# A change to a kernel

A Trainium2 kernel in raw Bass. Each change is traced through the code before it is run; then its result is given, and at the end why.

## The inputs

The reference program's inputs, by name, type and shape:

~~~text
x: float32 [8, 128, 256]
ctx_2048: float32 [8, 128, 256]
g_xattn: float32 [1]
g_ffn: float32 [1]
L0_xattn_ssm_kernel: float32 [16, 256]
L0_xattn_D: float32 [16]
L0_ffn_w_gate_up: float32 [2048, 256]
L0_ffn_w_proj: float32 [256, 1024]
~~~

## The kernel

This version passes the check below. Parts that the changes do not touch are left out, as marked.

~~~python
from contextlib import ExitStack
import concourse.bass as bass
from concourse import mybir
ALU = mybir.AluOpType
ACT = mybir.ActivationFunctionType
AX = mybir.AxisListType
F32 = mybir.dt.float32
F16 = mybir.dt.float16
BF16 = mybir.dt.bfloat16
RMAX = bass.bass_isa.ReduceOp.max
P = 128
B, D_MODEL, L = 8, 128, 256
H, HD = 16, 8
HID = 1024
LN_EPS = 1e-5
RMS_EPS = 2.0 ** -23
NB = 4
LB = L // P
UNITS = H * LB * NB
HU = LB * NB
WRAP = 12
PAIRS = 36
ROWS_A, ROWS_B = 5, 3
WIDE = 16
HG = 4
MB = HID // P
W_ORDER = (0, 2, 1, 3)
R = HID // P
GROUP = 64
CW = 512
CHUNKS = 2 * HID // CW
TOK = NB * P
def flamingo_layer(nc, x, ctx_in, g_xattn, g_ffn, w_turned, d_skip, w_gu, w_proj, out):
    ctx = ExitStack()
    with ctx:
        def sb(name, shape, dt):
            return ctx.enter_context(nc.sbuf_tensor(name, shape, dt))
        def sem(name):
            return ctx.enter_context(nc.semaphore(name))
        def view(buf, offset, *dims):
            row = 1
            for n in buf.shape[1:]:
                row *= n
            return bass.AP(tensor=buf, offset=offset, ap=[[row, P], *[list(d) for d in dims]])
# ... lines 45 to 48 left out
        toep = sb("toep", [P, H, L], F32)
        k_t = [sb(f"k_t{i}", [P, UNITS * WRAP], F32) for i in range(2)]
        q_t = [sb(f"q_t{i}", [P, UNITS * WRAP], F32) for i in range(2)]
        kv = [sb(f"kv{i}", [P, UNITS * PAIRS], F32) for i in range(2)]
        prod_a = sb("prod_a", [P, HU, ROWS_A, H * HD], F32)
        prod_b = sb("prod_b", [P, 2 * HG * HU * ROWS_B * WIDE], F32)
        fold_b = sb("fold_b", [P, HG * HU * WIDE], F32)
        sum_b = sb("sum_b", [P, HU, H * HD], F32)
# ... lines 57 to 62 left out
        w_scale = sb("w_scale", [P, CHUNKS, LB * CW], BF16)
        w_half = sb("w_half", [P, LB * CW], BF16)
        w_val = sb("w_val", [P, LB * CW], BF16)
        wp_abs = sb("wp_abs", [P, R, L], BF16)
        wp_sgn = sb("wp_sgn", [P, R, L], BF16)
        wp_scale = sb("wp_scale", [P, L], BF16)
# ... lines 69 to 71 left out
        anti = sb("anti", [P, P], F32)
        ones_col = sb("ones_col", [P, 2], F32)
        ones64 = sb("ones64", [P, P], BF16)
        ones8 = sb("ones8", [P, P], BF16)
        pick = sb("pick", [P, 2], BF16)
        d_row = sb("d_row", [P, H], F32)
# ... lines 78 to 83 left out
        minus_half = sb("minus_half", [P, NB], F32)
        s_max = sb("s_max", [P, 4], F32)
        h_scale = sb("h_scale", [P, 4], F32)
        ms = sb("ms", [P, 2 * NB], F32)
        ms_r = sb("ms_r", [P, 2 * NB], F32)
        coef = sb("coef", [P, 2 * NB], F32)
        h_val = sb("h_val", [P, 2, TOK], F32)
        d_eye = kv[1][:, 0:HG * P].rearrange("p (h m) -> p h m", h=HG)
        xt = [k_t[i][:, 0:1024].bitcast(F16).rearrange("p (s d t) -> p s d t", s=2, d=LB) for i in range(2)]
        h_hi = kv[0][:, 0:2048].bitcast(F16).rearrange("p (m t) -> p m t", m=MB)
        h_lo = kv[0][:, 2048:4096].bitcast(F16).rearrange("p (m t) -> p m t", m=MB)
        silu = w_nat[:, 0].rearrange("p r l -> p (r l)").bitcast(F32).rearrange("p (n t) -> p n t", n=2)
        h_sq = w_nat[:, 1].rearrange("p r l -> p (r l)").bitcast(F32).rearrange("p (n t) -> p n t", n=2)
        h_acc = wp_nat[:, 0, :].bitcast(F32)
        ps = ctx.enter_context(nc.psum_tensor("ps", [P, 8, 512], F32))
        TP, YB, GU = 0, 2, 4
        ld_ctx = [sem(f"ld_ctx{i}") for i in range(2)]
        ld_x = [sem(f"ld_x{i}") for i in range(2)]
        ld_t = [sem(f"ld_t{g}") for g in range(H // HG)]
        ld_small = sem("ld_small")
        ld_w = [sem(f"ld_w{n}") for n in range(3)]
        ident_ready = sem("ident_ready")
        consts_ready = sem("consts_ready")
        sel_ready = sem("sel_ready")
        b_zeroed = sem("b_zeroed")
        pool_step = sem("pool_step")
        dve_step = sem("dve_step")
        diag_ready = sem("diag_ready")
        var_ready = sem("var_ready")
        rstd_ready = sem("rstd_ready")
        norm_ready = sem("norm_ready")
        tp_written = sem("tp_written")
        tp_read = sem("tp_read")
        k_ready = [sem(f"k_ready{i}") for i in range(2)]
        q_ready = [sem(f"q_ready{i}") for i in range(2)]
        kv_ready = [sem(f"kv_ready{i}") for i in range(2)]
        y_ready = sem("y_ready")
        y_used = sem("y_used")
        sumb_ready = sem("sumb_ready")
        sum_ready = sem("sum_ready")
        scale_ready = sem("scale_ready")
        clip_ready = sem("clip_ready")
        wq_ready = sem("wq_ready")
        wpq_ready = sem("wpq_ready")
        smax_psum = sem("smax_psum")
        smax_col = sem("smax_col")
# ... lines 130 to 132 left out
        red_ready = sem("red_ready")
# ... lines 134 to 140 left out
        h_ready = sem("h_ready")
# ... lines 142 to 151 left out
        USE_K = (0, 6)
        USE_Q = (2, 8)
        USE_W = {0: 4, 2: 5, 1: 10, 3: 11}
        USE_WP = 12
        N_USES = USE_WP + 2
        ADDS = MB - 1
        def pair_products(eng, i, g):
            n = HG * HU
            k0, o0 = g * n * WRAP, g * n * PAIRS
            eng.tensor_tensor(view(kv[i], o0, (PAIRS, n), (HD, 4), (1, HD)),
                              view(k_t[i], k0, (WRAP, n), (0, 4), (1, HD)),
                              view(k_t[i], k0, (WRAP, n), (1, 4), (1, HD)), ALU.mult)
            eng.tensor_tensor(view(kv[i], o0 + 4 * HD, (PAIRS, n), (1, 4)),
                              view(k_t[i], k0, (WRAP, n), (1, 4)),
                              view(k_t[i], k0 + 4, (WRAP, n), (1, 4)), ALU.mult).then_inc(kv_ready[i], 1)
        def turned_x(i, part, n):
            return xt[i][:, part, :, 2 * P * n:2 * P * (n + 1)].rearrange("p d (b t) -> p b d t", b=2)
        def low_part(eng, i, m):
            n = MB * i + m
            eng.wait_ge(hhi_ready, n + 1)
            eng.tensor_tensor(h_lo[:, m, :], h_val[:, n % 2, :], h_hi[:, m, :], ALU.subtract)\
               .then_inc(hlo_ready[i], 1)
        block = ctx.enter_context(nc.Block())
        @block.sync
        def _(sp):
            def halves(t, i):
                return t[NB * i:NB * (i + 1)].rearrange("b p l -> p b l")
            def load_toeplitz(g):
                src = bass.AP(tensor=w_turned.tensor, offset=HG * g * (P + L), ap=[[1, P], [P + L, HG], [1, L]])
                sp.dma_start(toep[:, HG * g:HG * (g + 1), :], src).then_inc(ld_t[g], 16)
            sp.dma_start(c_nat[:, 0:NB, :], halves(ctx_in, 0)).then_inc(ld_ctx[0], 16)
            sp.dma_start(x_nat[:, 0:NB, :], halves(x, 0)).then_inc(ld_x[0], 16)
            load_toeplitz(0)
            load_toeplitz(1)
            load_toeplitz(2)
            load_toeplitz(3)
            sp.dma_start(c_nat[:, NB:B, :], halves(ctx_in, 1)).then_inc(ld_ctx[1], 16)
            sp.dma_start(x_nat[:, NB:B, :], halves(x, 1)).then_inc(ld_x[1], 16)
            for tb in range(B):
                sp.wait_ge(y_out, tb + 1)
                sp.dma_start(out[tb], x1[:, tb, :]).then_inc(stored, 16)
            sp.wait_ge(stored, 16 * B)
        @block.gpsimd
        def _(pool):
            steps = [0]
            def link(ins):
                steps[0] += 1
                ins.then_inc(pool_step, 1)
                pool.wait_ge(pool_step, steps[0])
            def inv_sqrt(k, n):
                pool.wait_ge(var_ready, n + 1)
                c = k if isinstance(k, slice) else slice(NB * k, NB * (k + 1))
                nc.gpsimd.tensor_tensor(rstd[:, c], var_eps[:, c], minus_half[:, 0:c.stop - c.start], ALU.pow)\
                    .then_inc(rstd_ready, 1)
            def diagonal(g):
                if g == 0:
                    pool.wait_ge(ld_small, 48)
                eye = view(anti, 0, (0, HG), (1, P))
                if g >= 1:
                    pool.wait_ge(diag_ready, g)
                link(nc.gpsimd.tensor_tensor(d_eye, eye, view(d_row, HG * g, (1, HG), (0, P)), ALU.mult))
                pool.wait_ge(ld_t[g], 16)
                t = toep[:, HG * g:HG * (g + 1), P:2 * P]
                nc.gpsimd.tensor_tensor(t, t, d_eye, ALU.add).then_inc(diag_ready, 1)
            def sum_rows_b(i, g):
                n = H // HG * i + g
                pool.wait_ge(y_used, HG * (n + 1))
                if i == 1 and g == 0:
                    pool.wait_ge(red_ready, NB)
                units = HG * HU
                row = [view(prod_b, n % 2 * units * ROWS_B * WIDE + r * WIDE, (ROWS_B * WIDE, units), (1, HD + 3))
                       for r in range(ROWS_B)]
                if n >= 1:
                    pool.wait_ge(sumb_ready, n)
                total = view(fold_b, 0, (WIDE, units), (1, HD + 3))
                link(nc.gpsimd.tensor_tensor(total, row[0], row[1], ALU.add))
                link(nc.gpsimd.tensor_tensor(total, total, row[2], ALU.add))
                nc.gpsimd.tensor_tensor(view(sum_b, HG * HD * g, (HD, HG), (H * HD, HU), (1, HD)),
                                        view(fold_b, 0, (HU * WIDE, HG), (WIDE, HU), (1, HD)),
                                        view(fold_b, HD, (HU * WIDE, HG), (WIDE, HU), (1, HD)),
                                        ALU.add).then_inc(sumb_ready, 1)
            def add_squares(i, m):
                n = MB * i + m
                pool.wait_ge(hsq_ready, n + 1)
                if i == 1 and m == 1:
                    pool.wait_ge(ssq_ready, 1)
                if m >= 2:
                    pool.wait_ge(hacc_ready, ADDS * i + m - 1)
                first = h_sq[:, 0, :] if m == 1 else h_acc
                nc.gpsimd.tensor_tensor(h_acc, first, h_sq[:, m % 2, :], ALU.add).then_inc(hacc_ready, 1)
            def coefs(i):
                pool.wait_ge(ms_ready, i + 1)
                if i == 0:
                    pool.wait_ge(tanh_ready, 1)
                c = slice(NB * i, NB * (i + 1))
                link(nc.gpsimd.tensor_tensor(ms_r[:, c], ms[:, c], minus_half[:], ALU.pow))
                nc.gpsimd.tensor_tensor(coef[:, c], ms_r[:, c], view(g_tanh, 1, (0, NB)), ALU.mult)\
                    .then_inc(coef_ready, 1)
            link(nc.gpsimd.memset(ident[:], 0.0))
            nc.gpsimd.affine_select(out=ident[:], in_=ident[:], compare_op=ALU.not_equal, fill=1.0, base=0,
                                    pattern=[[-1, P]], channel_multiplier=1).then_inc(ident_ready, 1)
            link(nc.gpsimd.memset(anti[:], 0.0))
            link(nc.gpsimd.affine_select(out=anti[:], in_=anti[:], compare_op=ALU.not_equal, fill=1.0, base=1 - P,
                                         pattern=[[1, P]], channel_multiplier=1))
            link(nc.gpsimd.memset(minus_half[:], -0.5))
            inv_sqrt(0, 0)
            diagonal(0)
            nc.gpsimd.memset(ones_col[:], 1.0)
            for n in range(2):
                pool.dma_start(w_nat[:, n, :, :], w_gu[HID * n:HID * (n + 1)].rearrange("(p r) l -> p r l", r=R))\
                    .then_inc(ld_w[n], 16)
            pool.dma_start(wp_nat[:], w_proj.rearrange("(t p) n -> p t n", p=P)).then_inc(ld_w[2], 16)
            nc.gpsimd.memset(fold_b[:], 0.0)
            nc.gpsimd.memset(prod_b[:], 0.0).then_inc(b_zeroed, 1)
            diagonal(1)
            diagonal(2)
            diagonal(3)
            link(nc.gpsimd.memset(ones8[:], 1.0))
            per = GROUP // R
            link(nc.gpsimd.affine_select(out=ones8[:], in_=ones8[:], compare_op=ALU.is_ge, fill=0.0, base=0,
                                         pattern=[[-per, P // per], [0, per]], channel_multiplier=1))
            nc.gpsimd.affine_select(out=ones8[:], in_=ones8[:], compare_op=ALU.is_ge, fill=0.0, base=per - 1,
                                    pattern=[[per, P // per], [0, per]],
                                    channel_multiplier=-1).then_inc(consts_ready, 1)
            inv_sqrt(1, 1)
            sum_rows_b(0, 0)
            pool.wait_ge(diag_ready, H // HG)
            pool.wait_ge(k_ready[1], 1)
            pair_products(nc.gpsimd, 1, 0)
            sum_rows_b(0, 1)
            pair_products(nc.gpsimd, 1, 1)
            sum_rows_b(0, 2)
            pair_products(nc.gpsimd, 1, 2)
            sum_rows_b(0, 3)
            pool.wait_ge(smax_col, 1)
            nc.gpsimd.partition_all_reduce(s_max[:, 1:2], s_max[:, 0:1], P, RMAX).then_inc(smax_all, 1)
            inv_sqrt(slice(2 * NB, 2 * NB + 2), 2)
            inv_sqrt(slice(2 * NB + 2, 3 * NB), 3)
            pair_products(nc.gpsimd, 1, 3)
            for m in range(MB):
                low_part(pool, 0, m)
                if m >= 1:
                    add_squares(0, m)
                if m % 2 == 1:
                    sum_rows_b(1, m // 2)
            inv_sqrt(slice(3 * NB, 3 * NB + 2), 4)
            inv_sqrt(slice(3 * NB + 2, 4 * NB), 5)
            coefs(0)
            for m in range(1, MB):
                add_squares(1, m)
            coefs(1)
        @block.scalar
        def _(act):
            act.dma_start(d_row[:], bass.AP(tensor=d_skip.tensor, offset=0, ap=[[0, P], [1, H]])).then_inc(ld_small, 16)
            for n, g in enumerate((g_xattn, g_ffn)):
                act.dma_start(g_raw[:, n:n + 1], bass.AP(tensor=g.tensor, offset=0, ap=[[0, P], [1, 1]]))\
                   .then_inc(ld_small, 16)
            act.wait_ge(ld_small, 48)
            nc.scalar.activation(g_tanh[:], g_raw[:], ACT.Tanh).then_inc(tanh_ready, 1)
            steps = [0]
            def evac_heads(dst, use, ready):
                for n in range(2):
                    act.wait_ge(tp_written, use + n + 1)
                    for lb in range(LB):
                        ins = nc.scalar.copy(
                            view(dst, lb * NB * WRAP + 2 * n * WRAP, (WRAP, 2), (HU * WRAP, H), (1, HD)),
                            view(ps, (TP + n) * 512 + lb * 256, (P, 2), (HD, H), (1, HD)))
                    ins.then_inc(tp_read, 1)
                act.wait_ge(tp_read, use + 2)
                nc.scalar.copy(view(dst, HD, (WRAP, UNITS), (1, 4)),
                               view(dst, 0, (WRAP, UNITS), (1, 4))).then_inc(ready, 1)
            def evac_w(use, a, s):
                act.wait_ge(tp_written, use + 1)
                bank = ps[:, TP + use % 2, :].bitcast(BF16)
                nc.scalar.activation(a, bank, ACT.Abs)
                nc.scalar.activation(s, bank, ACT.Sign).then_inc(tp_read, 1)
            def evac_scale(k):
                act.wait_ge(sum_ready, k + 1)
                bank = GU + 2 * (k % 2)
                nc.scalar.mul(w_scale[:, W_ORDER[k], :], view(ps, bank * 512, (1, LB * CW)), 1.0 / GROUP)\
                    .then_inc(scale_ready, 1)
            evac_heads(k_t[0], USE_K[0], k_ready[0])
            evac_heads(q_t[0], USE_Q[0], q_ready[0])
# ... lines 335 to 342 left out
            evac_scale(2)
            evac_scale(3)
            for n in range(2):
                r = slice(n * R // 2, (n + 1) * R // 2)
                evac_w(USE_WP + n, wp_abs[:, r, :], wp_sgn[:, r, :])
            act.wait_ge(sum_ready, CHUNKS + 1)
            nc.scalar.mul(wp_scale[:], ps[:, GU, 0:L], 1.0 / GROUP).then_inc(scale_ready, 1)
            def x_high(i):
                for n in range(2):
                    act.wait_ge(xt_psum, 2 * i + n + 1)
                    nc.scalar.copy(turned_x(i, 0, n), view(ps, (TP + n) * 512, (256, 2), (P, LB), (1, P)))\
                       .then_inc(xhi_ready, 1)
            def gate_silu(i, m):
                n = MB * i + m
                act.wait_ge(gate_ready, n + 1)
                if n >= 2:
                    act.wait_ge(h_ready, n - 1)
                nc.scalar.activation(silu[:, n % 2, :], ps[:, GU + 2 * (n % 2), :], ACT.Silu).then_inc(silu_ready, 1)
            def parts_of_h(i, m):
                n = MB * i + m
                act.wait_ge(h_ready, n + 1)
                if i == 1 and m == 0:
                    act.wait_ge(o_ready, NB)
                nc.scalar.copy(h_hi[:, m, :], h_val[:, n % 2, :]).then_inc(hhi_ready, 1)
                if m >= 2:
                    act.wait_ge(hacc_ready, ADDS * i + max(1, m - 2))
                elif i == 1:
                    act.wait_ge(hacc_ready, ADDS)
                nc.scalar.square(h_sq[:, m % 2, :], h_val[:, n % 2, :]).then_inc(hsq_ready, 1)
# ... lines 372 to 379 left out
        def _(dve):
            steps = [0]
            def link(ins):
                steps[0] += 1
                ins.then_inc(dve_step, 1)
                dve.wait_ge(dve_step, steps[0])
            def norm_stats(src, k, i, bs):
                for b in bs:
                    last = nc.vector.bn_stats(stats[:, NB * k + b, :], src[:, NB * i + b, :])
                link(last)
                for b in bs:
                    last = nc.vector.bn_aggr(mv[:, NB * k + b, :], stats[:, NB * k + b, :])
                link(last)
                c = slice(NB * k + bs[0], NB * k + bs[-1] + 1)
                nc.vector.tensor_scalar(var_eps[:, c], mv[:, c, 1], LN_EPS, None, ALU.add).then_inc(var_ready, 1)
            def normalise(src, k, i, bs, turned):
                for b in bs:
                    o = (NB * i + b) * L
                    dst = view(n_nat, o + P - 1, (P, LB), (-1, P)) if turned else view(n_nat, o, (P, LB), (1, P))
                    nc.vector.tensor_scalar(dst, view(src, o, (P, LB), (1, P)), mv[:, NB * k + b, 0:1],
                                            rstd[:, NB * k + b:NB * k + b + 1],
                                            ALU.subtract, ALU.mult).then_inc(norm_ready, 1)
            def products(i, h):
                n = H * i + h
                dve.wait_ge(y_ready, n + 1)
                y0, q0 = (YB + n % 2) * 512, h * HU * WRAP
                a0, b0 = h * HD, h % (2 * HG) * HU * ROWS_B * WIDE
                if n >= 2 * HG and h % HG == 0:
                    dve.wait_ge(sumb_ready, n // HG - 1)
                if n == H:
                    dve.wait_ge(red_ready, NB)
                nc.vector.tensor_tensor(view(prod_a, a0, (ROWS_A * P, HU), (P, 4), (1, HD)),
                                        view(ps, y0, (PAIRS, HU), (HD, 4), (1, HD)),
                                        view(q_t[i], q0, (WRAP, HU), (1, 4), (1, HD)), ALU.mult)
                nc.vector.tensor_tensor(view(prod_a, a0 + 4 * P, (ROWS_A * P, HU), (4, 2), (1, 4)),
                                        view(ps, y0 + 4 * HD, (PAIRS, HU), (0, 2), (1, 4)),
                                        view(q_t[i], q0 + 4, (WRAP, HU), (4, 2), (1, 4)), ALU.mult)
                nc.vector.tensor_tensor(view(prod_b, b0 + 1, (ROWS_B * WIDE, HU), (WIDE + 1, ROWS_B), (1, HD)),
                                        view(ps, y0 + HD, (PAIRS, HU), (HD, ROWS_B), (1, HD)),
                                        view(q_t[i], q0, (WRAP, HU), (0, ROWS_B), (1, HD)),
                                        ALU.mult).then_inc(y_used, 1)
            def clip(k):
                s = w_scale[:, W_ORDER[k], :]
                dve.wait_ge(scale_ready, k + 1)
                nc.vector.tensor_scalar(s, s, 1e-8, None, ALU.max).then_inc(clip_ready, 1)
            def ternary(a, sgn, s, half, val, dst, done):
                nc.vector.tensor_scalar(half, s, 0.5, None, ALU.mult)
                link(nc.vector.tensor_tensor(val, s, a, ALU.subtract))
                link(nc.vector.tensor_tensor(val, a, val, ALU.add))
                link(nc.vector.tensor_tensor(a, a, half, ALU.is_gt))
                link(nc.vector.tensor_tensor(val, val, a, ALU.mult))
                nc.vector.tensor_tensor(dst, val, sgn, ALU.mult).then_inc(done, 1)
            def quantise(k):
                c = W_ORDER[k]
                dve.wait_ge(clip_ready, k + 1)
                dve.wait_ge(wq_ready, k) if k else None
                dst = wq[:, :, CW * c:CW * (c + 1)]
                pair = lambda t: t.rearrange("p (d j) -> p d j", d=LB)
                ternary(*(pair(t) for t in (w_abs[:, c, :], w_sgn[:, c, :], w_scale[:, c, :], w_half[:], w_val[:])),
                        dst, wq_ready)
            def quantise_projection():
                dve.wait_ge(scale_ready, CHUNKS + 1)
                link(nc.vector.tensor_scalar(wp_scale[:], wp_scale[:], 1e-8, None, ALU.max))
                link(nc.vector.tensor_scalar(wp_half[:], wp_scale[:], 0.5, None, ALU.mult))
                s, half = view(wp_scale, 0, (0, R), (1, L)), view(wp_half, 0, (0, R), (1, L))
                link(nc.vector.tensor_tensor(wpq[:], s, wp_abs[:], ALU.subtract))
                link(nc.vector.tensor_tensor(wpq[:], wp_abs[:], wpq[:], ALU.add))
                link(nc.vector.tensor_tensor(wp_abs[:], wp_abs[:], half, ALU.is_gt))
                link(nc.vector.tensor_tensor(wpq[:], wpq[:], wp_abs[:], ALU.mult))
                nc.vector.tensor_tensor(wpq[:], wpq[:], wp_sgn[:], ALU.mult).then_inc(wpq_ready, 1)
            def hidden_scale():
                dve.wait_ge(smax_psum, 1)
                nc.vector.tensor_reduce(s_max[:, 0:1], ps[:, GU + 3, 0:2 * LB * 2 * HID // P], AX.X, ALU.max)\
                    .then_inc(smax_col, 1)
            def hidden_scale_2():
                dve.wait_ge(smax_all, 1)
                link(nc.vector.reciprocal(s_max[:, 2:3], s_max[:, 1:2]))
                link(nc.vector.scalar_tensor_tensor(h_scale[:, 0:1], s_max[:, 2:3], 0.5, s_max[:, 2:3],
                                                    ALU.mult, ALU.mult))
                link(nc.vector.scalar_tensor_tensor(h_scale[:, 1:2], h_scale[:, 0:1], RMS_EPS, h_scale[:, 0:1],
                                                    ALU.mult, ALU.mult))
            def residual(i, b):
                if i == 0 and b == 0:
                    dve.wait_ge(tanh_ready, 1)
                dve.wait_ge(red_ready, NB * i + b + 1)
                o = (NB * i + b) * L
                nc.vector.scalar_tensor_tensor(
                    view(x1, o, (P, LB), (1, P)), view(ps, (GU + b) * 512 + P - 1, (P, LB), (-1, P)),
                    g_tanh[:, 0:1], view(x_nat, o, (P, LB), (1, P)), ALU.mult, ALU.add).then_inc(x1_ready, 1)
            def second_norm(i, between):
                for n in range(2):
                    bs = (2 * n, 2 * n + 1)
                    for b in bs:
                        residual(i, b)
                    dve.wait_ge(x1_ready, NB * i + bs[-1] + 1)
                    norm_stats(x1, 2 + i, i, bs)
                for n in range(2):
                    dve.wait_ge(rstd_ready, 3 + 2 * i + n)
                    normalise(x1, 2 + i, i, (2 * n, 2 * n + 1), False)
                    if n == 0:
                        between()
            def x_low(i):
                for n in range(2):
                    dve.wait_ge(xhi_ready, 2 * i + n + 1)
                    nc.vector.tensor_tensor(turned_x(i, 1, n),
                                            view(ps, (TP + n) * 512, (256, 2), (P, LB), (1, P)),
                                            turned_x(i, 0, n), ALU.subtract).then_inc(xlo_ready, 1)
            def hidden(i, m):
# ... lines 488 to 490 left out
                if n >= 2:
# ... lines 492 to 495 left out
                    else:
                        dve.wait_ge(hlo_ready[0], MB - 1 + m)
                nc.vector.scalar_tensor_tensor(h_val[:, n % 2, :], ps[:, GU + 2 * (n % 2) + 1, :], h_scale[:, 0:1],
                                               silu[:, n % 2, :], ALU.mult, ALU.mult).then_inc(h_ready, 1)
            def mean_squares(i):
                dve.wait_ge(ssq_ready, i + 1)
                nc.vector.tensor_scalar(ms[:, NB * i:NB * (i + 1)], ps[:, YB, 0:NB], 1.0 / HID, h_scale[:, 1:2],
                                        ALU.mult, ALU.add).then_inc(ms_ready, 1)
            def result(i, b):
                tb = NB * i + b
                dve.wait_ge(coef_ready, i + 1)
                dve.wait_ge(o_ready, tb + 1)
                nc.vector.scalar_tensor_tensor(x1[:, tb, :], ps[:, TP + tb % 2, 0:L], coef[:, tb:tb + 1],
                                               x1[:, tb, :], ALU.mult, ALU.add).then_inc(y_out, 1)
            nc.vector.memset(pick[:], 0.0)
            link(nc.vector.memset(ones64[:], 0.0))
            for n in range(P // GROUP):
                g0 = GROUP * n
                nc.vector.memset(ones64[g0:g0 + GROUP, g0:g0 + GROUP], 1.0)
                nc.vector.memset(pick[g0:g0 + 1, n:n + 1], 1.0).then_inc(sel_ready, 1)
            dve.wait_ge(ident_ready, 1)
            nc.vector.tensor_copy(ident_b[:], ident[:]).then_inc(sel_ready, 1)
            half = tuple(range(NB))
            dve.wait_ge(ld_x[0], 16)
            norm_stats(x_nat, 0, 0, half)
            dve.wait_ge(k_ready[0], 1)
            pair_products(nc.vector, 0, 0)
            dve.wait_ge(rstd_ready, 1)
            normalise(x_nat, 0, 0, half, True)
            for g in range(1, H // HG):
                pair_products(nc.vector, 0, g)
            dve.wait_ge(q_ready[0], 1)
            dve.wait_ge(b_zeroed, 1)
            for h in range(H):
                products(0, h)
                if h == 3:
                    dve.wait_ge(ld_x[1], 16)
                    norm_stats(x_nat, 1, 1, half)
                if h == 5:
                    dve.wait_ge(rstd_ready, 2)
                    normalise(x_nat, 1, 1, half, True)
                if h == 7:
                    clip(0)
                if h == 8:
                    clip(1)
                    quantise(0)
                if h == 11:
                    quantise(1)
                if h == 13:
                    clip(2)
                if h == 14:
                    clip(3)
            hidden_scale()
            def first_of_second_half():
                hidden_scale_2()
                dve.wait_ge(q_ready[1], 1)
                products(1, 0)
                products(1, 1)
            second_norm(0, first_of_second_half)
            x_low(0)
            for m in range(MB):
                hidden(0, m)
                if m < MB - 1:
                    products(1, 2 * m + 2)
                    products(1, 2 * m + 3)
                if m < 2:
                    quantise(2 + m)
                if m == 3:
                    quantise_projection()
            second_norm(1, lambda: mean_squares(0))
            for b in range(NB):
                result(0, b)
            x_low(1)
            for m in range(MB):
                hidden(1, m)
                if m >= 1:
# ... lines 572 to 574 left out
            for b in range(NB):
                result(1, b)
        @block.tensor
        def _(pe):
            def transpose(dst, src, start=True, stop=True):
                eye = ident if src.dtype == F32 else ident_b
                return nc.tensor.matmul(dst, src, eye[:], start=start, stop=stop, is_transpose=True)
            def tp_bank(use):
                if use >= 2:
                    pe.wait_ge(tp_read, use - 1)
                return TP + use % 2
            def heads(src, i, use):
                for n in range(2):
                    bank = tp_bank(use + n)
                    for lb in range(LB):
                        for b in range(2):
                            last = transpose(ps[:, bank, 256 * lb + P * b:256 * lb + P * (b + 1)],
                                             src[:, NB * i + 2 * n + b, P * lb:P * (lb + 1)])
                    last.then_inc(tp_written, 1)
            def ctx_heads(i):
                pe.wait_ge(ld_ctx[i], 16)
                heads(c_nat, i, USE_K[i])
            def q_heads(i):
                pe.wait_ge(norm_ready, NB * (i + 1))
                heads(n_nat, i, USE_Q[i])
            def conv(i, h):
                n = H * i + h
                if i == 0 and h % HG == 0:
                    pe.wait_ge(diag_ready, h // HG + 1)
                if h % HG == 0:
                    pe.wait_ge(kv_ready[i], h // HG + 1)
                if n >= 2:
                    pe.wait_ge(y_used, n - 1)
                o, w = h * HU * PAIRS, NB * PAIRS
                bank = YB + n % 2
                nc.tensor.matmul(ps[:, bank, 0:2 * w], toep[:, h, P:2 * P], kv[i][:, o:o + 2 * w], start=True, stop=False)
                nc.tensor.matmul(ps[:, bank, w:2 * w], toep[:, h, 0:P], kv[i][:, o:o + w],
                                 start=False, stop=True).then_inc(y_ready, 1)
            def w_transposes(c):
                half, r0 = c * CW // HID, (c * CW % HID) // P
                if c % 2 == 0:
                    pe.wait_ge(ld_w[half], 16)
                bank = ps[:, tp_bank(USE_W[c]), :].bitcast(BF16)
                for n in range(LB):
                    for r in range(CW // P):
                        o = CW * n + P * r
                        last = transpose(bank[:, o:o + P], w_nat[:, half, r0 + r, P * n:P * (n + 1)])
                last.then_inc(tp_written, 1)
            def group_sums(k):
                c = W_ORDER[k]
                pe.wait_ge(tp_read, USE_W[c] + 1)
                if k >= 2:
                    pe.wait_ge(scale_ready, k - 1)
                bank = GU + 2 * (k % 2)
                for n in range(LB):
                    last = nc.tensor.matmul(ps[:, bank + n, :], ones64[:], w_abs[:, c, CW * n:CW * (n + 1)],
                                            start=True, stop=True)
                last.then_inc(sum_ready, 1)
            def wp_transposes():
                pe.wait_ge(ld_w[2], 16)
                for n in range(2):
                    bank = ps[:, tp_bank(USE_WP + n), :].bitcast(BF16)
                    for r in range(R // 2 * n, R // 2 * (n + 1)):
                        for d in range(LB):
                            o = L * (r % (R // 2)) + P * d
                            last = transpose(bank[:, o:o + P], wp_nat[:, d, r::R])
                    last.then_inc(tp_written, 1)
            def wp_sums():
                pe.wait_ge(consts_ready, 1)
                pe.wait_ge(tp_read, N_USES)
                pe.wait_ge(scale_ready, CHUNKS)
                for r in range(R):
                    last = nc.tensor.matmul(ps[:, GU, 0:L], ones8[:], wp_abs[:, r, :], start=(r == 0), stop=(r == R - 1))
                last.then_inc(sum_ready, 1)
            def pick_scales():
                pe.wait_ge(clip_ready, CHUNKS)
                for c in range(CHUNKS):
                    for r in range(LB * CW // P):
                        o = 2 * (LB * CW // P * c + r)
                        last = nc.tensor.matmul(ps[:, GU + 3, o:o + 2], w_scale[:, c, P * r:P * (r + 1)],
                                                pick[:], start=True, stop=True)
                last.then_inc(smax_psum, 1)
            def reduce_rows(i):
                pe.wait_ge(y_used, H * (i + 1))
                pe.wait_ge(sumb_ready, H // HG * (i + 1))
                if i == 0:
                    pe.wait_ge(scale_ready, CHUNKS + 1)
                else:
                    pe.wait_ge(h_ready, MB)
                for b in range(NB):
                    if i == 0 and b == 3:
                        pe.wait_ge(smax_col, 1)
                    for lb in range(LB):
                        u = lb * NB + b
                        dst = ps[:, GU + b, P * lb:P * (lb + 1)]
                        for r in range(ROWS_A):
                            transpose(dst, prod_a[:, u, r, :], r == 0, False)
                        last = transpose(dst, sum_b[:, u, :], False, True)
                    last.then_inc(red_ready, 1)
            def x_transposes(i):
                if i == 0:
                    pe.wait_ge(tp_read, N_USES)
                else:
                    pe.wait_ge(y_out, NB)
                for n in range(2):
                    pe.wait_ge(norm_ready, NB * (2 + i) + 2 * n + 2)
                    for b in range(2):
                        for d in range(LB):
                            last = transpose(ps[:, TP + n, 256 * b + P * d:256 * b + P * (d + 1)],
                                             n_nat[:, NB * i + 2 * n + b, P * d:P * (d + 1)])
                    last.then_inc(xt_psum, 1)
            def gate_up(i, m):
                n = MB * i + m
                bank = GU + 2 * (n % 2)
                if m == 0:
                    pe.wait_ge(xlo_ready, 2 * i + 2)
                if n == 0:
                    pe.wait_ge(wq_ready, 2)
                if n == MB // 2:
                    pe.wait_ge(wq_ready, CHUNKS)
                if n >= 2:
                    pe.wait_ge(h_ready, n - 1)
                for half, ready in enumerate((gate_ready, up_ready)):
                    for d in range(LB):
                        for part in range(2):
                            last = nc.tensor.matmul(ps[:, bank + half, :],
                                                    wq[:, d, HID * half + P * m:HID * half + P * (m + 1)],
                                                    xt[i][:, part, d, :],
                                                    start=(d == 0 and part == 0), stop=(d == 1 and part == 1))
                    last.then_inc(ready, 1)
            def project(i, b):
                tb = NB * i + b
                bank = TP + tb % 2
                if b >= 2:
                    pe.wait_ge(y_out, tb - 1)
                elif b == 0:
                    pe.wait_ge(xlo_ready, 2 * i + 2)
                    pe.wait_ge(wpq_ready, 1)
                t = slice(P * b, P * (b + 1))
                for m in range(MB):
                    if b == 0:
                        pe.wait_ge(hhi_ready, MB * i + m + 1)
                    for part in range(2):
                        if b == 0 and part == 1:
                            pe.wait_ge(hlo_ready[i], m + 1)
                        last = nc.tensor.matmul(ps[:, bank, 0:L], (h_hi, h_lo)[part][:, m, t], wpq[:, m, :],
                                                start=(m == 0 and part == 0), stop=(m == MB - 1 and part == 1))
                last.then_inc(o_ready, 1)
            def sum_squares(i):
                pe.wait_ge(hacc_ready, ADDS * (i + 1))
                pe.wait_ge(y_used, 2 * H)
                for b in range(NB):
                    last = nc.tensor.matmul(ps[:, YB, b:b + 1], h_acc[:, P * b:P * (b + 1)], ones_col[:, 0:1],
                                            start=True, stop=True)
                last.then_inc(ssq_ready, 1)
            pe.wait_ge(ident_ready, 1)
            ctx_heads(0)
# ... lines 732 to 752 left out
                if h == 11:
                    group_sums(2)
                if h == 12:
                    group_sums(3)
                if h == 13:
                    wp_transposes()
            wp_sums()
            pick_scales()
            reduce_rows(0)
            conv(1, 0)
            conv(1, 1)
            x_transposes(0)
            for m in range(MB):
                gate_up(0, m)
                if m < MB - 1:
                    conv(1, 2 * m + 2)
                    conv(1, 2 * m + 3)
            project(0, 0)
            reduce_rows(1)
            sum_squares(0)
            project(0, 1)
            project(0, 2)
            project(0, 3)
            x_transposes(1)
            for m in range(MB):
                gate_up(1, m)
            project(1, 0)
            sum_squares(1)
            for b in range(1, NB):
                project(1, b)
def kernel(x, ctx_2048, g_xattn, g_ffn, L0_xattn_ssm_kernel, L0_xattn_D, L0_ffn_w_gate_up, L0_ffn_w_proj):
# ... lines 784 to 794 left out
    args = [nc.dram_tensor(name, a.shape, mybir.dt.from_np(a.dtype), kind="ExternalInput").ap()
            for name, a in arrays.items()]
    out = nc.dram_tensor("out", (B, D_MODEL, L), F32, kind="ExternalOutput").ap()
# ... lines 798 to 800 left out
~~~

## The check

Each version is built for the chip and then run in the instruction-level simulator with its race detector on. The run must end, and the outputs must be finite and agree with the reference within bounds. A version can fail by a data race, a semaphore race, a deadlock, NaN or inf, wrong values, a read of memory that it has not written, or a refusal by the build. The simulator fills memory that was never written with NaN and refuses most reads of bytes that still belong to an earlier tile.

## Change 1, to the kernel above

~~~diff
--- before.py
+++ after.py
@@ -88,7 +88,7 @@
         ms_r = sb("ms_r", [P, 2 * NB], F32)
         coef = sb("coef", [P, 2 * NB], F32)
         h_val = sb("h_val", [P, 2, TOK], F32)
-        d_eye = kv[1][:, 0:HG * P].rearrange("p (h m) -> p h m", h=HG)
+        d_eye = kv[1][:, 0:H * P].rearrange("p (h m) -> p h m", h=H)
         xt = [k_t[i][:, 0:1024].bitcast(F16).rearrange("p (s d t) -> p s d t", s=2, d=LB) for i in range(2)]
         h_hi = kv[0][:, 0:2048].bitcast(F16).rearrange("p (m t) -> p m t", m=MB)
         h_lo = kv[0][:, 2048:4096].bitcast(F16).rearrange("p (m t) -> p m t", m=MB)
@@ -105,7 +105,6 @@
         ident_ready = sem("ident_ready")
         consts_ready = sem("consts_ready")
         sel_ready = sem("sel_ready")
-        b_zeroed = sem("b_zeroed")
         pool_step = sem("pool_step")
         dve_step = sem("dve_step")
         diag_ready = sem("diag_ready")
@@ -117,6 +116,7 @@
         k_ready = [sem(f"k_ready{i}") for i in range(2)]
         q_ready = [sem(f"q_ready{i}") for i in range(2)]
         kv_ready = [sem(f"kv_ready{i}") for i in range(2)]
+        kv_first = sem("kv_first")
         y_ready = sem("y_ready")
         y_used = sem("y_used")
         sumb_ready = sem("sumb_ready")
@@ -163,7 +163,8 @@
                               view(k_t[i], k0, (WRAP, n), (1, 4), (1, HD)), ALU.mult)
             eng.tensor_tensor(view(kv[i], o0 + 4 * HD, (PAIRS, n), (1, 4)),
                               view(k_t[i], k0, (WRAP, n), (1, 4)),
-                              view(k_t[i], k0 + 4, (WRAP, n), (1, 4)), ALU.mult).then_inc(kv_ready[i], 1)
+                              view(k_t[i], k0 + 4, (WRAP, n), (1, 4)), ALU.mult)\
+               .then_inc(kv_first if i == 0 and g < 2 else kv_ready[i], 1)
         def turned_x(i, part, n):
             return xt[i][:, part, :, 2 * P * n:2 * P * (n + 1)].rearrange("p d (b t) -> p b d t", b=2)
         def low_part(eng, i, m):
@@ -204,15 +205,10 @@
                 nc.gpsimd.tensor_tensor(rstd[:, c], var_eps[:, c], minus_half[:, 0:c.stop - c.start], ALU.pow)\
                     .then_inc(rstd_ready, 1)
             def diagonal(g):
-                if g == 0:
-                    pool.wait_ge(ld_small, 48)
-                eye = view(anti, 0, (0, HG), (1, P))
-                if g >= 1:
-                    pool.wait_ge(diag_ready, g)
-                link(nc.gpsimd.tensor_tensor(d_eye, eye, view(d_row, HG * g, (1, HG), (0, P)), ALU.mult))
+                h = slice(HG * g, HG * (g + 1))
                 pool.wait_ge(ld_t[g], 16)
-                t = toep[:, HG * g:HG * (g + 1), P:2 * P]
-                nc.gpsimd.tensor_tensor(t, t, d_eye, ALU.add).then_inc(diag_ready, 1)
+                nc.gpsimd.tensor_tensor(toep[:, h, P:2 * P], toep[:, h, P:2 * P], d_eye[:, h, :], ALU.add)\
+                    .then_inc(diag_ready, 1)
             def sum_rows_b(i, g):
                 n = H // HG * i + g
                 pool.wait_ge(y_used, HG * (n + 1))
@@ -253,19 +249,23 @@
             link(nc.gpsimd.memset(anti[:], 0.0))
             link(nc.gpsimd.affine_select(out=anti[:], in_=anti[:], compare_op=ALU.not_equal, fill=1.0, base=1 - P,
                                          pattern=[[1, P]], channel_multiplier=1))
-            link(nc.gpsimd.memset(minus_half[:], -0.5))
-            inv_sqrt(0, 0)
-            diagonal(0)
-            nc.gpsimd.memset(ones_col[:], 1.0)
+            nc.gpsimd.memset(minus_half[:], -0.5)
             for n in range(2):
                 pool.dma_start(w_nat[:, n, :, :], w_gu[HID * n:HID * (n + 1)].rearrange("(p r) l -> p r l", r=R))\
                     .then_inc(ld_w[n], 16)
             pool.dma_start(wp_nat[:], w_proj.rearrange("(t p) n -> p t n", p=P)).then_inc(ld_w[2], 16)
-            nc.gpsimd.memset(fold_b[:], 0.0)
-            nc.gpsimd.memset(prod_b[:], 0.0).then_inc(b_zeroed, 1)
+            pool.wait_ge(ld_small, 48)
+            link(nc.gpsimd.tensor_tensor(d_eye, view(anti, 0, (0, H), (1, P)), view(d_row, 0, (1, H), (0, P)), ALU.mult))
+            inv_sqrt(0, 0)
+            diagonal(0)
             diagonal(1)
+            pool.wait_ge(k_ready[0], 1)
+            pair_products(nc.gpsimd, 0, 2)
             diagonal(2)
+            pair_products(nc.gpsimd, 0, 3)
             diagonal(3)
+            inv_sqrt(1, 1)
+            sum_rows_b(0, 0)
             link(nc.gpsimd.memset(ones8[:], 1.0))
             per = GROUP // R
             link(nc.gpsimd.affine_select(out=ones8[:], in_=ones8[:], compare_op=ALU.is_ge, fill=0.0, base=0,
@@ -273,20 +273,18 @@
             nc.gpsimd.affine_select(out=ones8[:], in_=ones8[:], compare_op=ALU.is_ge, fill=0.0, base=per - 1,
                                     pattern=[[per, P // per], [0, per]],
                                     channel_multiplier=-1).then_inc(consts_ready, 1)
-            inv_sqrt(1, 1)
-            sum_rows_b(0, 0)
+            sum_rows_b(0, 1)
             pool.wait_ge(diag_ready, H // HG)
             pool.wait_ge(k_ready[1], 1)
             pair_products(nc.gpsimd, 1, 0)
-            sum_rows_b(0, 1)
+            sum_rows_b(0, 2)
+            sum_rows_b(0, 3)
             pair_products(nc.gpsimd, 1, 1)
-            sum_rows_b(0, 2)
-            pair_products(nc.gpsimd, 1, 2)
-            sum_rows_b(0, 3)
             pool.wait_ge(smax_col, 1)
             nc.gpsimd.partition_all_reduce(s_max[:, 1:2], s_max[:, 0:1], P, RMAX).then_inc(smax_all, 1)
             inv_sqrt(slice(2 * NB, 2 * NB + 2), 2)
             inv_sqrt(slice(2 * NB + 2, 3 * NB), 3)
+            pair_products(nc.gpsimd, 1, 2)
             pair_products(nc.gpsimd, 1, 3)
             for m in range(MB):
                 low_part(pool, 0, m)
@@ -294,9 +292,9 @@
                     add_squares(0, m)
                 if m % 2 == 1:
                     sum_rows_b(1, m // 2)
+            coefs(0)
             inv_sqrt(slice(3 * NB, 3 * NB + 2), 4)
             inv_sqrt(slice(3 * NB + 2, 4 * NB), 5)
-            coefs(0)
             for m in range(1, MB):
                 add_squares(1, m)
             coefs(1)
@@ -346,7 +344,7 @@
                 r = slice(n * R // 2, (n + 1) * R // 2)
                 evac_w(USE_WP + n, wp_abs[:, r, :], wp_sgn[:, r, :])
             act.wait_ge(sum_ready, CHUNKS + 1)
-            nc.scalar.mul(wp_scale[:], ps[:, GU, 0:L], 1.0 / GROUP).then_inc(scale_ready, 1)
+            nc.scalar.mul(wp_scale[:], ps[:, TP, 0:L], 1.0 / GROUP).then_inc(scale_ready, 1)
             def x_high(i):
                 for n in range(2):
                     act.wait_ge(xt_psum, 2 * i + n + 1)
@@ -449,7 +447,7 @@
                 nc.vector.tensor_tensor(wpq[:], wpq[:], wp_sgn[:], ALU.mult).then_inc(wpq_ready, 1)
             def hidden_scale():
                 dve.wait_ge(smax_psum, 1)
-                nc.vector.tensor_reduce(s_max[:, 0:1], ps[:, GU + 3, 0:2 * LB * 2 * HID // P], AX.X, ALU.max)\
+                nc.vector.tensor_reduce(s_max[:, 0:1], ps[:, TP + 1, 0:2 * LB * 2 * HID // P], AX.X, ALU.max)\
                     .then_inc(smax_col, 1)
             def hidden_scale_2():
                 dve.wait_ge(smax_all, 1)
@@ -507,6 +505,9 @@
                 dve.wait_ge(o_ready, tb + 1)
                 nc.vector.scalar_tensor_tensor(x1[:, tb, :], ps[:, TP + tb % 2, 0:L], coef[:, tb:tb + 1],
                                                x1[:, tb, :], ALU.mult, ALU.add).then_inc(y_out, 1)
+            nc.vector.memset(ones_col[:], 1.0)
+            nc.vector.memset(fold_b[:], 0.0)
+            nc.vector.memset(prod_b[:], 0.0)
             nc.vector.memset(pick[:], 0.0)
             link(nc.vector.memset(ones64[:], 0.0))
             for n in range(P // GROUP):
@@ -522,29 +523,22 @@
             pair_products(nc.vector, 0, 0)
             dve.wait_ge(rstd_ready, 1)
             normalise(x_nat, 0, 0, half, True)
-            for g in range(1, H // HG):
-                pair_products(nc.vector, 0, g)
+            pair_products(nc.vector, 0, 1)
             dve.wait_ge(q_ready[0], 1)
-            dve.wait_ge(b_zeroed, 1)
             for h in range(H):
                 products(0, h)
-                if h == 3:
+                if h == 6:
                     dve.wait_ge(ld_x[1], 16)
                     norm_stats(x_nat, 1, 1, half)
-                if h == 5:
+                if h == 8:
                     dve.wait_ge(rstd_ready, 2)
                     normalise(x_nat, 1, 1, half, True)
-                if h == 7:
-                    clip(0)
-                if h == 8:
-                    clip(1)
-                    quantise(0)
-                if h == 11:
-                    quantise(1)
-                if h == 13:
-                    clip(2)
-                if h == 14:
-                    clip(3)
+            clip(0)
+            quantise(0)
+            clip(1)
+            quantise(1)
+            clip(2)
+            clip(3)
             hidden_scale()
             def first_of_second_half():
                 hidden_scale_2()
@@ -558,11 +552,11 @@
                 if m < MB - 1:
                     products(1, 2 * m + 2)
                     products(1, 2 * m + 3)
-                if m < 2:
-                    quantise(2 + m)
-                if m == 3:
-                    quantise_projection()
-            second_norm(1, lambda: mean_squares(0))
+                if m in (1, 2):
+                    quantise(1 + m)
+            quantise_projection()
+            mean_squares(0)
+            second_norm(1, lambda: None)
             for b in range(NB):
                 result(0, b)
             x_low(1)
@@ -578,7 +572,8 @@
         def _(pe):
             def transpose(dst, src, start=True, stop=True):
                 eye = ident if src.dtype == F32 else ident_b
-                return nc.tensor.matmul(dst, src, eye[:], start=start, stop=stop, is_transpose=True)
+                return nc.tensor.matmul(dst, src, eye[:], start=start, stop=stop, is_transpose=True,
+                                        skip_group_check=True)
             def tp_bank(use):
                 if use >= 2:
                     pe.wait_ge(tp_read, use - 1)
@@ -602,7 +597,11 @@
                 if i == 0 and h % HG == 0:
                     pe.wait_ge(diag_ready, h // HG + 1)
                 if h % HG == 0:
-                    pe.wait_ge(kv_ready[i], h // HG + 1)
+                    g = h // HG
+                    if i == 0 and g < 2:
+                        pe.wait_ge(kv_first, g + 1)
+                    else:
+                        pe.wait_ge(kv_ready[i], g + 1 if i else g - 1)
                 if n >= 2:
                     pe.wait_ge(y_used, n - 1)
                 o, w = h * HU * PAIRS, NB * PAIRS
@@ -644,36 +643,40 @@
                 pe.wait_ge(tp_read, N_USES)
                 pe.wait_ge(scale_ready, CHUNKS)
                 for r in range(R):
-                    last = nc.tensor.matmul(ps[:, GU, 0:L], ones8[:], wp_abs[:, r, :], start=(r == 0), stop=(r == R - 1))
+                    last = nc.tensor.matmul(ps[:, TP, 0:L], ones8[:], wp_abs[:, r, :], start=(r == 0), stop=(r == R - 1))
                 last.then_inc(sum_ready, 1)
             def pick_scales():
                 pe.wait_ge(clip_ready, CHUNKS)
                 for c in range(CHUNKS):
                     for r in range(LB * CW // P):
                         o = 2 * (LB * CW // P * c + r)
-                        last = nc.tensor.matmul(ps[:, GU + 3, o:o + 2], w_scale[:, c, P * r:P * (r + 1)],
+                        last = nc.tensor.matmul(ps[:, TP + 1, o:o + 2], w_scale[:, c, P * r:P * (r + 1)],
                                                 pick[:], start=True, stop=True)
                 last.then_inc(smax_psum, 1)
-            def reduce_rows(i):
-                pe.wait_ge(y_used, H * (i + 1))
-                pe.wait_ge(sumb_ready, H // HG * (i + 1))
-                if i == 0:
-                    pe.wait_ge(scale_ready, CHUNKS + 1)
+            def reduce_rows(i, second):
+                if second:
+                    pe.wait_ge(sumb_ready, H // HG * (i + 1))
                 else:
-                    pe.wait_ge(h_ready, MB)
+                    pe.wait_ge(y_used, H * (i + 1))
+                    if i == 0:
+                        pe.wait_ge(scale_ready, CHUNKS)
+                    else:
+                        pe.wait_ge(h_ready, MB)
                 for b in range(NB):
-                    if i == 0 and b == 3:
-                        pe.wait_ge(smax_col, 1)
                     for lb in range(LB):
                         u = lb * NB + b
                         dst = ps[:, GU + b, P * lb:P * (lb + 1)]
-                        for r in range(ROWS_A):
-                            transpose(dst, prod_a[:, u, r, :], r == 0, False)
-                        last = transpose(dst, sum_b[:, u, :], False, True)
-                    last.then_inc(red_ready, 1)
+                        if second:
+                            last = transpose(dst, sum_b[:, u, :], False, lb == LB - 1)
+                        else:
+                            for r in range(ROWS_A):
+                                transpose(dst, prod_a[:, u, r, :], lb == 0 and r == 0, False)
+                    if second:
+                        last.then_inc(red_ready, 1)
             def x_transposes(i):
                 if i == 0:
-                    pe.wait_ge(tp_read, N_USES)
+                    pe.wait_ge(scale_ready, CHUNKS + 1)
+                    pe.wait_ge(smax_col, 1)
                 else:
                     pe.wait_ge(y_out, NB)
                 for n in range(2):
@@ -756,9 +759,10 @@
                     group_sums(3)
                 if h == 13:
                     wp_transposes()
+            reduce_rows(0, False)
             wp_sums()
             pick_scales()
-            reduce_rows(0)
+            reduce_rows(0, True)
             conv(1, 0)
             conv(1, 1)
             x_transposes(0)
@@ -767,12 +771,11 @@
                 if m < MB - 1:
                     conv(1, 2 * m + 2)
                     conv(1, 2 * m + 3)
-            project(0, 0)
-            reduce_rows(1)
+            reduce_rows(1, False)
             sum_squares(0)
-            project(0, 1)
-            project(0, 2)
-            project(0, 3)
+            reduce_rows(1, True)
+            for b in range(NB):
+                project(0, b)
             x_transposes(1)
             for m in range(MB):
                 gate_up(1, m)
~~~

### Trace

1. The hunks in order.
   - `d_eye` grows to `kv[1][:, 0:2048]` in 16 heads.
   - Semaphore `b_zeroed` goes and `kv_first` comes, used by `pair_products` for i=0, g<2.
   - `diagonal` becomes one add and loses the `ld_small` and `diag_ready` waits.
   - Pool prologue: `minus_half` loses its link, one `d_eye` product for all heads, `ones_col`, `fold_b`, `prod_b` memsets leave, Pool takes pair groups (0,2),(0,3), later Pool work is reordered, `coefs(0)` moves up.
   - `wp_scale` and `hidden_scale` read banks TP and TP+1 instead of GU and GU+3.
   - DVE takes the three memsets, groups (0,0),(0,1), norms at h=6/8, clips and quantises after the heads, `quantise_projection` and `mean_squares(0)` after the m loop.
   - PE: `skip_group_check=True` on transposes, new conv waits, `reduce_rows` in two passes, new waits in `x_transposes`, new tail order.

2. `d_eye` space and ordering. `kv[1]` has 128*36 = 4608 floats, so 2048 fit. The operands have shape [128,16,128] with `anti` at step 0 over heads and `d_row` at step 0 over columns: legal SBUF operands for Pool. The product is linked: `pool_step` reaches 4 (ident, two for anti, d_eye), and Pool waits for it before `diagonal(0)`. Does dropping `wait_ge(diag_ready, g)` expose anything? It guarded an overwrite of `d_eye`, and none remains. The next writer of `kv[1]` is `pair_products(1,0)`, behind `pool.wait_ge(diag_ready, 4)`. `ld_small` 48 is awaited before the product.

3. `minus_half` is unlinked; does `inv_sqrt(0,0)` read it early? Between them stands the linked `d_eye` product. Each Q7 core takes its own partitions in order and the increment comes when all cores finish, so the memset is complete after that wait.

4. Moved memsets. `prod_b` and `fold_b` are zeroed on DVE ahead of `link(memset(ones64))`, whose wait covers them before DVE's `products(0,0)`, VectorE being a strict FIFO. Pool first touches `fold_b` and `prod_b` after `wait_ge(y_used, 4)`, incremented by later DVE work. Columns 11..15 of each 16-wide fold row are read at offset `HD` and are therefore zero. `ones_col` is read by PE in `sum_squares` behind `y_used` 32. All have a writer and an order.

5. Pair groups. DVE increments `kv_first` for g=0,1; PE waits 1 at h=0, 2 at h=4. Pool increments `kv_ready[0]` for g=2,3; PE waits `g - 1` = 1 at h=8, 2 at h=12. One engine per semaphore, so neither count is ambiguous. Pool has `wait_ge(k_ready[0], 1)`. For i=1 the wait is g+1 with four Pool increments. `k_t[0]` is reused as `xt[0]` only after `xt_psum`, which follows conv(0,12) on PE, hence Pool's reads.

6. Early liveness. Pool: `inv_sqrt(0,0)` needs DVE's first stats; diagonals need loads; `inv_sqrt(1,1)` needs `var_ready` 2, after products(0,6). conv(0,6) needs `diag_ready` 2 and `kv_first` 2, both earlier. DVE's normalise for half 1 now follows products(0,8), which needs conv(0,8). Would PE sit in `q_heads(1)`, waiting `norm_ready` 8, before conv(0,8)? The place of that call is left out (hidden, kernel); only an upper bound is visible: use 8 precedes use 10, whose reads `group_sums(2)` at h=11 needs. A call at h=8, 9 or 10 is live, one at h=5..7 would hang. This stays a residual risk.

7. Clips and quantises. DVE after h=15: clip(0), quantise(0) waits `clip_ready` 1; clip(1), quantise(1) waits 2 and `wq_ready` 1; clips 2 and 3. `evac_scale` on ScalarE does not wait on clips, and `group_sums(2)`, `(3)` wait `scale_ready` 1, 2. `pick_scales` waits `clip_ready` 4. In the m loop m=1 gives quantise(2), m=2 quantise(3), both before hidden(0,3); PE needs `wq_ready` 4 at gate_up(0,4). Live.

8. Bank TP for `wp_sums`, TP+1 for `pick_scales`. Former users are uses 12 and 13; `pe.wait_ge(tp_read, N_USES)` = 14 covers both. Readers: ScalarE after `sum_ready` 5, DVE after `smax_psum`. The next writer `x_transposes(0)` waits `scale_ready` 5 and `smax_col` 1. Columns 0:64 written equal columns read. Closed.

9. Two-pass reduction in PSUM. First pass, bank GU+b: start only at lb=0, r=0, which clears bits for the whole 2 KiB bank on all four quadrants. lb=0 r=1..4 accumulate. lb=1 r=0 has start False; its columns 128..255 have clear bits, so it overwrites stale data, then r=1..4 add. Second pass adds `sum_b` with start False. Does anything clear bits in between? `wp_sums` and `pick_scales` start only in TP banks; for i=1, `sum_squares(0)` starts only in YB. The sums are 5 rows plus `sum_b`, as before. Using start at lb=1 would also have been harmless to data only in one pass; here it would clear lb=0's bits, and the new condition avoids that.

10. Hazards of that pass. i=0: `scale_ready` 4 covers all `evac_scale` reads of GU..GU+3. i=1: `h_ready` 8 follows both the silu and DVE reads of gate banks. `prod_a` rewrite waits `red_ready` 4, incremented in the second pass, later than first-pass reads on in-order PE. `sum_b` rewrite in `sum_rows_b(1,0)` also waits it. DVE residual reads only after `red_ready`. The stop flag arrives on lb=1 only; conv too stops on a subset of its started columns, and transposes skip the group check. The Trainium skill does not say what that builder option accepts.

11. Middle liveness. PE: first pass (y_used 16), wp_sums (`consts_ready`, after `sum_rows_b(0,0)` on Pool), pick_scales, second pass (`sumb_ready` 4). Pool reaches sum_rows_b(0,3) before waiting `smax_col`, so no cycle. DVE hidden_scale, residuals, then smax_all and rstd 3 from Pool: var_ready 3, 4 come before. conv(1,0) needs `kv_ready[1]` 1, already done; conv(1,8) needs 3, issued by Pool before its m loop. products(1,8) needs `sumb_ready` 5, from Pool at m=1 with y_used 20.

12. Tail. PE: first pass i=1, `sum_squares(0)` (hacc 7, y_used 32), second pass (`sumb_ready` 8 from Pool m=7), projects. DVE: quantise_projection (`scale_ready` 5), mean_squares(0) (`ssq_ready` 1), second_norm(1) (`red_ready` 5..8). Pool: coefs(0) needs `ms_ready` 1, then inv_sqrt on var_ready 5, 6. These orders match. project(0,2) waits `y_out` 1, from result(0,0), whose needs are issued earlier. `sum_squares(1)` rewrites YB only after hacc 14, which descends from hidden(1), later than mean_squares(0). `h_scale` is linked before use.

13. Weighing. No printed line yields a fault. The riskiest new access is the second-pass `transpose(dst, sum_b..., False, ...)` onto bits left from an earlier pass, closed by `lb == 0 and r == 0` and by the scale sums moving to TP banks. The remaining doubt is the hidden place of `q_heads(1)` against the later normalise, which would be a hang. The forecast is a pass.

Verdict before the run: it passes the check (chance of passing: 83 in 100).

### Result

The version passed the check.

## Why change 1 passed

A near version failed with a data race:

~~~text
RaceCondition: Single-core race (core 0)
READ(k_t0) without proper synchronization with prior op WRITE(k_t0) which is Activation instruction #5, but this READ is only synchronized with Activation instructions through #0.
Prior Instruction I-268 : ACT TensorCopy wait:S[tp_written]>=1 out=[dt.float32@k_t0_set:[[1536, 128], [12, 2], [96, 16], [1, 8]]] in=[dt.float32@ps_set:[[4096, 128], [1, 256]]] 
Current Instruction I-103 :  PL TensorTensor out=[dt.float32@kv0_set+2304:[[4608, 128], [36, 32], [1, 32]]] in=[dt.float32@k_t0_set+768:[[1536, 128], [12, 32], [0, 4], [1, 8]], dt.float32@k_t0_set+768:[[1536, 128], [12, 32], [1, 4], [1, 8]]] op=AluOpType.mult 
~~~

From that version to this one:

~~~diff
--- before.py
+++ after.py
@@ -117,4 +117,5 @@
         q_ready = [sem(f"q_ready{i}") for i in range(2)]
         kv_ready = [sem(f"kv_ready{i}") for i in range(2)]
+        kv_first = sem("kv_first")
         y_ready = sem("y_ready")
         y_used = sem("y_used")
@@ -163,5 +164,6 @@
             eng.tensor_tensor(view(kv[i], o0 + 4 * HD, (PAIRS, n), (1, 4)),
                               view(k_t[i], k0, (WRAP, n), (1, 4)),
-                              view(k_t[i], k0 + 4, (WRAP, n), (1, 4)), ALU.mult).then_inc(kv_ready[i], 1)
+                              view(k_t[i], k0 + 4, (WRAP, n), (1, 4)), ALU.mult)\
+               .then_inc(kv_first if i == 0 and g < 2 else kv_ready[i], 1)
         def turned_x(i, part, n):
             return xt[i][:, part, :, 2 * P * n:2 * P * (n + 1)].rearrange("p d (b t) -> p b d t", b=2)
@@ -258,4 +260,5 @@
             diagonal(0)
             diagonal(1)
+            pool.wait_ge(k_ready[0], 1)
             pair_products(nc.gpsimd, 0, 2)
             diagonal(2)
@@ -595,5 +598,9 @@
                     pe.wait_ge(diag_ready, h // HG + 1)
                 if h % HG == 0:
-                    pe.wait_ge(kv_ready[i], h // HG + 1)
+                    g = h // HG
+                    if i == 0 and g < 2:
+                        pe.wait_ge(kv_first, g + 1)
+                    else:
+                        pe.wait_ge(kv_ready[i], g + 1 if i else g - 1)
                 if n >= 2:
                     pe.wait_ge(y_used, n - 1)
~~~

The easiest place to break was the pair work moved to Pool. `pair_products(nc.gpsimd, 0, 2)` reads `k_t[0]`, which ScalarE fills in `evac_heads`. `pool.wait_ge(k_ready[0], 1)` orders that read, because `k_ready[0]` is incremented by the last copy, the wrap copy, which itself waits `tp_read`. The same wait serves group 3, later in Pool's order.

The near version lacked that line. Its message names Pool's read `I-103`, of `k_t0_set+768` (group 2: 2 × 32 × 12 = 768), against ScalarE's write `I-268`, and says Pool was synchronised with Activation only through #0. In the kernel before change 1 DVE made all four groups of half 0, behind `dve.wait_ge(k_ready[0], 1)`.

The near version also let Pool and DVE both increment `kv_ready[0]`, so conv's count for group 0 could be met by Pool's increments. `kv_first` separates them: DVE raises it to 2, Pool raises `kv_ready[0]` to 2, and conv waits 1, 2 on the first and `g - 1` = 1, 2 on the second. The message does not show this second fault; a failure from it is not run.

The rule, from the code and the message: a cross-engine read needs a wait from which the writer's completion follows.

On a chip. No chip run of this version is shown, and a pass in the simulator leaves that open.

The trace in hindsight. The forecast was right. Step 5 decided it: one incrementing engine per semaphore, and Pool's wait on `k_ready[0]`. Step 6 is false where it says "A call at h=8, 9 or 10 is live": DVE normalises half 1 after `products(0, 8)`, which needs conv(0,8), so a `q_heads(1)` placed before conv in the h=8 trip would hang. Only a place after conv(0,8) is live. Step 6 rested on left-out lines, as it said; the pass settles that the hidden place does not hang in the simulator. Step 10 left open what the builder option accepts; the check accepted it. Step 9's bit bookkeeping agrees with the Trainium skill's PSUM page: the first start clears the bank's bits, and the untouched columns are overwritten.

To carry over. When part of a producer's work moves to another engine, give that engine its own wait on the inputs' completion semaphore, and check that no semaphore on which a wait counts only part of the increments now mixes increments from two unordered engines.
